# A change to a kernel

A Trainium2 kernel in raw Bass. Each change is traced through the code before it is run; then its result is given, and at the end why.

## The inputs

From the reference program:

~~~python
kernel_name = 'mk_decoder_postln_d1_seqx_r8_eb86b8'
~~~

The reference program's inputs, by name, type and shape:

~~~text
x: float32 [8, 128, 512]
ctx_4096: float32 [8, 128, 512]
mask_1x1xSxS2_ff0: float32 [1, 1, 128, 128]
L0_attn_w_in: float32 [1284, 512]
L0_attn_conv_w: float32 [768, 4]
L0_attn_conv_b: float32 [768]
L0_attn_A_log: float32 [4]
L0_attn_D: float32 [4]
L0_attn_dt_bias: float32 [4]
L0_attn_w_out: float32 [512, 512]
L0_attn_ln1_w: float32 [512]
L0_attn_ln2_w: float32 [512]
L0_attn_gate_w: float32 [1792, 512]
L0_attn_up_w: float32 [1792, 512]
L0_attn_down_w: float32 [512, 1792]
L0_xattn_Wq: float32 [4096, 512]
L0_xattn_Wk: float32 [1024, 512]
L0_xattn_Wv: float32 [1024, 512]
L0_xattn_Wo: float32 [512, 4096]
L0_xattn_q_norm_w: float32 [128]
L0_xattn_k_norm_w: float32 [128]
L0_ffn_router_w: float32 [4, 512]
L0_ffn_A: float32 [4, 16, 512]
L0_ffn_B: float32 [4, 512, 16]
~~~

## The kernel

This version passes the check below. Parts that the changes do not touch are left out, as marked.

~~~python
from contextlib import ExitStack
import concourse.bass as bass
from concourse import mybir
B, L, DM = 8, 128, 512
P = 128
KT = DM // P
HALF = 4
NTOK = HALF * L
NH, DSTATE, DCONV = 4, 128, 4
NCONV = 6
NPIECE = NCONV + NH
INTER = 1792
MLP_IT = INTER // (2 * P)
GROUPS, GH, HD = 8, 4, 128
NE, RANK = 4, 16
EPS = 1e-5
LORA_SCALE = 4.0
ATANH_TERMS = 8
def build_program(nc, x, ctx_t, mask, consts, fold_in, chan, rows, w_dt, w_in, w_out, w_gu, w_dn,
# ... lines 20 to 25 left out
    X = mybir.AxisListType.X
    ctx = ExitStack()
    with ctx:
        def sb(where, name, shape, dt=fp32):
            return where.enter_context(nc.sbuf_tensor(name, shape, dt))
        def sem(name):
            return ctx.enter_context(nc.semaphore(name))
# ... lines 33 to 36 left out
        res = sb(ctx, "res", [P, B, DM])
# ... lines 38 to 46 left out
        xn = sb(ctx, "xn", [P, 2, DM])
        junk = sb(ctx, "junk", [P, DM], bf16)
        stat = sb(ctx, "stat", [P, 32])
        var = sb(ctx, "var", [P, 48])
        rstd = sb(ctx, "rstd", [P, 48])
        lnb = sb(ctx, "lnb", [P, B])
        bst = sb(ctx, "bst", [P, 2, 6])
        mv = sb(ctx, "mv", [P, 48, 2])
        with ExitStack() as m:
            row_sb = sb(m, "row_sb", [P, 2 * DM + 3 * NH])
# ... lines 57 to 62 left out
            dt_sb = sb(m, "dt_sb", [P, B * NH])
# ... lines 64 to 70 left out
            zt = sb(m, "zt", [P, NH, B * L])
# ... lines 72 to 78 left out
        ctx_hi = sb(ctx, "ctx_hi", [P, KT, B * L], f32r)
        ctx_lo = sb(ctx, "ctx_lo", [P, KT, B * L], f32r)
        with ExitStack() as m:
            h_hi = sb(m, "h_hi", [P, 2, B * L], f32r)
            h_lo = sb(m, "h_lo", [P, 2, B * L], f32r)
            sg = sb(m, "sg", [P, 2, NTOK])
            hb = sb(m, "hb", [P, 2, NTOK])
            xre = sb(m, "xre", [P, B, DM])
        with ExitStack() as m:
# ... lines 88 to 99 left out
            qv = sb(m, "qv", [P, 2 * GH, HALF])
            qr = sb(m, "qr", [P, 2 * GH, HALF])
            nmax = sb(m, "nmax", [P, 2, GH])
            psum_ = sb(m, "psum_", [P, 2, GH])
            prec = sb(m, "prec", [P, 2, GH])
            ra_sb = sb(m, "ra_sb", [P, KT, NE + NE * RANK])
# ... lines 106 to 113 stand in the diff
            gsum = sb(m, "gsum", [P, B])
            midt = sb(m, "midt", [NE * RANK, B, P])
            mr = sb(m, "mr", [P, B])
            fold = sb(m, "fold", [P, P])
            qpart = sb(m, "qpart", [P, 2, GH * 16])
            with ExitStack() as early:
                q2 = sb(early, "q2", [P, 2, NTOK])
                q2t = sb(early, "q2t", [P, NTOK])
            x2t = sb(m, "x2t", [P, 2, KT, P])
            mid = sb(m, "mid", [P, B, NE, RANK])
        bank = [ctx.enter_context(nc.psum_tensor(f"bank{i}", [P, 512], fp32)) for i in range(8)]
        ld_x = [sem(f"ld_x{b}") for b in range(B)]
# ... lines 126 to 137 left out
        n_ssq, n_var, n_rstd, n_x = sem("n_ssq"), sem("n_var"), sem("n_rstd"), sem("n_x")
        n_t, n_hi, n_lo, n_bn, n_mv = sem("n_t"), sem("n_hi"), sem("n_lo"), sem("n_bn"), sem("n_mv")
        n_b, vlo_done = sem("n_b"), sem("vlo_done")
# ... lines 141 to 171 left out
        kt_mm, kt_ev = sem("kt_mm"), sem("kt_ev")
        s_mm, s_done, max_done, p_exp, p_rec, p_norm = (sem("s_mm"), sem("s_done"), sem("max_done"),
                                                        sem("p_exp"), sem("p_rec"), sem("p_norm"))
        pt_mm, pthi_done, ptlo_done = sem("pt_mm"), sem("pthi_done"), sem("ptlo_done")
        pv_mm, othi_done, otlo_done = sem("pv_mm"), sem("othi_done"), sem("otlo_done")
        d_mm, d_add = sem("d_mm"), sem("d_add")
# ... lines 178 to 183 stand in the diff
        WKV_COL = 0
        WQ_COL = [1024, 1536, 3072, 3584]
        OUT_BANK = [6, 6, 6, 6, 6, 7, 6, 7]
# ... lines 187 to 192 stand in the diff
            return raw_b[:, (p - 4) * 512:(p - 3) * 512] if 4 <= p < 8 else raw_a[:, p % 8 * 512:(p % 8 + 1) * 512]
        @block.sync
        def _(sp_eng):
            def load_x(b):
                sp_eng.dma_start(res[:, b, :], x[b]).then_inc(ld_x[b], 16)
            def load_win(p):
# ... lines 199 to 203 left out
            sp_eng.dma_start(row_sb[:, 0:DM], rows[0:DM].partition_broadcast(P)).then_inc(ld_small[1], 16)
# ... lines 205 to 210 left out
            sp_eng.dma_start(row_sb[:, DM:], rows[DM:].partition_broadcast(P)).then_inc(ld_small[5], 16)
# ... lines 212 to 246 left out
            sp_eng.wait_ge(n_x, 16)
# ... lines 248 to 264 left out
            sp_eng.wait_ge(n_x, 24)
            sp_eng.dma_start(mask_sb[:, :], mask).then_inc(ld_small[4], 16)
            sp_eng.dma_start(ra_sb[:, :, :], w_ra).then_inc(ld_lora[0], 16)
            sp_eng.dma_start(bl_sb[:, :], w_b).then_inc(ld_lora[1], 16)
# ... lines 269 to 280 left out
            for b in range(B):
                sp_eng.wait_ge(n_x, 33 + b)
                sp_eng.dma_start(out[b], res[:, b, :]).then_inc(st_out, 16)
            sp_eng.wait_ge(st_out, 16 * B)
        @block.tensor
        def _(pe):
            mm = nc.tensor.matmul
# ... lines 288 to 291 left out
            def norm_t(i, banks):
                pe.wait_ge(n_x, i + 1)
# ... lines 294 to 333 left out
            def ssm1(b):
# ... lines 335 to 342 left out
                mm(bank[2][:, :], strict, md[:, b % 2, :, :], start=True, stop=True).then_inc(cum_mm, 1)
                if b >= 2:
                    pe.wait_ge(att_done, b - 1)
                mm(bank[3 + b % 2][:, :], xbc[:, n, 1, tok], xbc[:, n, 2:6, tok], start=True, stop=True).then_inc(sc_mm, 1)
            def ssm2(b):
# ... lines 348 to 351 left out
                mm(bank[5][:, :], xtok[:, b % 2, :], att[:, :, :], start=True, stop=True).then_inc(y_mm, 1)
# ... lines 353 to 459 left out
            def mlp_step(c):
                first, last = (isinstance(c, int) and c == x for x in (0, MLP_IT - 1))
# ... lines 462 to 507 left out
            def qs_step(g, n):
# ... lines 509 to 512 left out
                mm(bank[7][:, 0:GH * 16], fold[:, :], qpart[:, n, :], start=True, stop=True).then_inc(qs_mm, 1)
# ... lines 514 to 519 left out
            def s_step(g, jj):
# ... lines 521 to 524 left out
                if not (isinstance(g, int) and t_i == 0):
                    pe.wait_ge(s_done, t_i)
# ... lines 527 to 531 left out
            def pt_step(g, jj):
                t_i = 8 * g + jj
                pe.wait_ge(p_norm, t_i + 1)
                if not (isinstance(g, int) and t_i == 0):
                    pe.wait_ge(ptlo_done, t_i)
                for h in range(GH):
                    t = nc.tensor.transpose(bank[4][:, h * L:(h + 1) * L], pb[:, jj % 2, h, :], ident)
                t.then_inc(pt_mm, 1)
            def pv_step(g, jj):
                t_i = 8 * g + jj
                pe.wait_ge(ptlo_done, t_i + 1)
                if not (isinstance(g, int) and t_i == 0):
                    pe.wait_ge(otlo_done, t_i)
# ... lines 545 to 547 left out
            def d_step(g, jj):
                t_i = 8 * g + jj
                pe.wait_ge(otlo_done, t_i + 1)
                if not (isinstance(g, int) and t_i == 0):
                    pe.wait_ge(d_add, t_i)
                for h in range(GH):
                    hs = slice(h * L, (h + 1) * L)
                    c0 = WO_COL[h]
                    if jj == 0:
                        pe.wait_ge(wo_l, 4 * g + h + 1)
                    t = mm3(bank[6][:, :], ot_hi[:, hs], ot_lo[:, hs], w_hi[:, c0:c0 + 512],
                            w_lo[:, c0:c0 + 512], h == 0, h == GH - 1)
                t.then_inc(d_mm, 1)
            def slot(g, jj, lead=True, before=True):
# ... lines 562 to 568 left out
                else:
                    kt_step(pg, pn)
                    if lead:
                        q_step(g + 1, n, 0)
                s_step(*((g, jj + 1) if j < 3 else (pg, 4 * pn)))
                pt_step(g, jj)
                if before:
                    d_step(*((g, jj - 1) if jj else (g - 1, 7)))
# ... lines 577 to 588 left out
            mm(bank[7][:, 0:48], fold[:, :], qpart[:, 0, 0:48], start=True, stop=True).then_inc(qsa_mm, 1)
# ... lines 590 to 592 left out
            mm(bank[7][:, 48:64], fold[:, :], qpart[:, 0, 48:64], start=True, stop=True).then_inc(qs_mm, 1)
            s_step(0, 0)
            slot(0, 0, before=False)
            with pe.Fori(0, GROUPS - 1) as g:
                for jj in range(1, 8):
                    slot(g, jj)
                slot(g + 1, 0)
            def lora_in(b):
# ... lines 601 to 609 stand in the diff
                pe.wait_ge(n_x, i + 1)
                if i >= 26:
                    pe.wait_ge(f_x2t, i - 25)
                for k in range(KT):
                    t = nc.tensor.transpose(tb[i % 2][:, k * P:(k + 1) * P], res[:, i - 24, k * P:(k + 1) * P],
                                            ident)
# ... lines 616 to 647 stand in the diff
                slot(last, jj, lead=False)
            pe.wait_ge(kt_ev, 2 * GROUPS)
# ... lines 650 to 670 stand in the diff
            A = nc.scalar.activation
            def square(i):
                if i < 8:
                    act.wait_ge(ld_x[i], 16)
                else:
                    act.wait_ge(o_add, i - 7)
                if i >= 1:
                    act.wait_ge(n_ssq, i)
                A(junk[:, :], res[:, i % 8, :], ACT.Square, accum_out=stat[:, i:i + 1]).then_inc(n_ssq, 1)
            def norm_hi(i, banks):
                act.wait_ge(n_t, i + 1)
                b = i % 8
                A(act_hi[:, :, b * L:(b + 1) * L], banks[i % 2][:, :].rearrange("p (k n) -> p k n", k=KT),
                  ACT.Copy).then_inc(n_hi, 1)
            def win_hi(p):
                act.wait_ge(ld_win[p % 8], 16 * (p // 8 + 1))
                A(w_hi[:, p * 512:(p + 1) * 512], mamba_raw(p), ACT.Copy).then_inc(win_h, 1)
# ... lines 688 to 695 left out
            A(wdt_hi[:, :], wdt_raw[:, :], ACT.Copy).then_inc(dt_w, 1)
# ... lines 697 to 699 left out
            A(a2[:, :], row_sb[:, 2 * DM:2 * DM + NH], ACT.Exp).then_inc(setup_a, 1)
# ... lines 701 to 703 left out
            def in_evac(f):
                n, p = order[f]
                act.wait_ge(in_mm, f + 1)
                if p < NCONV:
# ... lines 708 to 712 left out
                    A(pre[:, q % 2, :, DCONV - 1:], bank[f % 2][:, :].rearrange("p (s n) -> p s n", s=HALF),
                      ACT.Copy)
                    if q >= 3:
                        act.wait_ge(conv_out, q - 2)
                    A(cbuf[:, q % 3, :], bank[f % 2][:, :], ACT.Identity,
                      bias=cw[:, NCONV * DCONV + p:NCONV * DCONV + p + 1],
                      scale=cw[:, p * DCONV + DCONV - 1:p * DCONV + DCONV]).then_inc(conv_ev, 1)
                else:
# ... lines 721 to 723 left out
                    A(th[:, 0, :], bank[f % 2][:, :], ACT.Tanh, scale=0.5).then_inc(z_th, 1)
            def conv_tanh(q):
# ... lines 726 to 728 left out
                A(th[:, 1 + q % 2, :], cbuf[:, q % 3, :], ACT.Tanh).then_inc(conv_th, 1)
            def dt_evac(n):
# ... lines 731 to 733 left out
                A(dt_row[:, :], bank[6][0:NH, :], ACT.Copy).then_inc(dt_ev, 1)
            def dt_exp(n):
                act.wait_ge(dt_a, n + 1)
                A(sp[:, 2, :], sp[:, 1, :], ACT.Exp).then_inc(dt_exp_done, 1)
            def x_evac(b):
# ... lines 739 to 741 left out
                A(xtok[:, b % 2, :], bank[7][:, 0:P], ACT.Copy).then_inc(xt_ev, 1)
# ... lines 743 to 751 left out
            def y_split(b):
# ... lines 753 to 755 left out
                A(y_hi[:, b % 4, :, :], yb[:, b % 2, :, :], ACT.Copy).then_inc(yhi_done, 1)
# ... lines 757 to 812 left out
            def wout_hi(k):
# ... lines 814 to 816 left out
                A(w_hi[:, OUT_COL + k * 512:OUT_COL + (k + 1) * 512], raw_b[:, k * 512:(k + 1) * 512],
                  ACT.Copy).then_inc(wout_h, 1)
# ... lines 819 to 833 left out
            def gu_hi(c, i):
# ... lines 835 to 839 left out
                A(w_hi[:, GU_COL + i * 512:GU_COL + (i + 1) * 512], raw_a[:, i * 512:(i + 1) * 512],
                  ACT.Copy).then_inc(gu_h, 1)
            def dn_hi(c, i):
# ... lines 843 to 845 left out
                A(w_hi[:, DN_COL + i * 512:DN_COL + (i + 1) * 512], raw_b[:, i * 512:(i + 1) * 512],
                  ACT.Copy).then_inc(dn_h, 1)
# ... lines 848 to 867 left out
            def silu(c, m_i):
# ... lines 869 to 871 left out
                A(sg[:, m_i % 2, :], bank[(2, 4)[m_i % 2]][:, :], ACT.Silu).then_inc(silu_done, 1)
            def h_split(c, m_i):
# ... lines 874 to 877 left out
                A(h_hi[:, k, n * NTOK:(n + 1) * NTOK], hb[:, m_i % 2, :], ACT.Copy).then_inc(hhi_done, 1)
            def ctx_split(i):
                act.wait_ge(ld_ctx[i % 2], 16 * (i // 2 + 1))
                if i == 0:
                    act.wait_ge(o_mm, 8)
                    act.wait_ge(n_x, 16)
                A(ctx_hi[:, i // 2, i % 2 * 512:(i % 2 + 1) * 512],
                  raw_b[:, 1024 + i % 2 * 512:1536 + i % 2 * 512], ACT.Copy).then_inc(cx_h, 1)
            def mlp_step(c):
                first, last = (isinstance(c, int) and c == x for x in (0, MLP_IT - 1))
# ... lines 888 to 909 left out
            def wkv_hi(g, i):
# ... lines 911 to 915 left out
                A(w_hi[:, WKV_COL + i * 512:WKV_COL + (i + 1) * 512], raw_b[:, i * 512:(i + 1) * 512],
                  ACT.Copy).then_inc(wkv_h, 1)
            def wq_hi(g, h):
# ... lines 919 to 923 left out
                A(w_hi[:, WQ_COL[h]:WQ_COL[h] + 512], raw_a[:, h * 512:(h + 1) * 512],
                  ACT.Copy).then_inc(wq_h, 1)
# ... lines 926 to 937 left out
            def q_evac(g, n, h):
# ... lines 939 to 942 left out
                A(q2[:, h % 2, :], bank[(5 * n + h) % 2][:, :], ACT.Square).then_inc(qsq_done, 1)
                if not (isinstance(g, int) and 8 * g + 4 * n < 8):
                    act.wait_ge(s_mm, 8 * g + 4 * n - 4)
                A(q_t[:, n, h, :], bank[(5 * n + h) % 2][:, :], ACT.Copy).then_inc(q_ev, 1)
            def kv_evac(g, n, j):
# ... lines 948 to 957 left out
                A(v_hi[:, n, j, :], kv_bank(g, n, j)[:, HD:2 * HD], ACT.Copy).then_inc(vhi_done, 1)
            def kt_evac(g, n):
# ... lines 960 to 965 left out
                A(k_t[:, n, :], bank[(5 * n + 4) % 2][:, :], ACT.Copy, scale=qk_w[:, 0:1]).then_inc(kt_ev, 1)
            def softmax_exp(g, jj):
                t_i = 8 * g + jj
                act.wait_ge(max_done, t_i + 1)
                for h in range(GH):
                    t = A(pb[:, jj % 2, h, :], pb[:, jj % 2, h, :], ACT.Exp, bias=nmax[:, jj % 2, h:h + 1],
                          accum_out=psum_[:, jj % 2, h:h + 1])
                t.then_inc(p_exp, 1)
            def pt_evac(g, jj):
# ... lines 975 to 977 left out
                A(pt_hi[:, :], bank[4][:, :], ACT.Copy).then_inc(pthi_done, 1)
            def ot_evac(g, jj):
# ... lines 980 to 982 left out
                A(ot_hi[:, :], bank[5][:, :], ACT.Copy).then_inc(othi_done, 1)
            def slot(g, jj, lead=True, refill=True):
# ... lines 985 to 991 left out
                else:
                    kt_evac(pg, pn)
                    if lead:
# ... lines 995 to 1007 left out
            def ln_apply(i):
                act.wait_ge(n_b, i - 15)
                A(res[:, i - 16, :], res[:, i - 16, :], ACT.Identity, bias=lnb[:, i - 16:i - 15],
                  scale=rstd[:, i:i + 1]).then_inc(n_x, 1)
# ... lines 1012 to 1029 left out
            with act.Fori(0, GROUPS - 1) as g:
# ... lines 1031 to 1033 left out
            def x2_evac(b):
                act.wait_ge(n_t, 25 + b)
                if b >= 2:
                    act.wait_ge(ra_mm, b - 1)
                A(x2t[:, b % 2, :, :], tb[b % 2][:, :].rearrange("p (k n) -> p k n", k=KT), ACT.Copy)\
                    .then_inc(f_x2t, 1)
            def last_norm(b):
                act.wait_ge(n_rstd, 33 + b)
                act.wait_ge(mr_done, b + 1)
                A(res[:, b, :], res[:, b, :], ACT.Identity, bias=mr[:, b:b + 1], scale=rstd[:, 32 + b:33 + b])\
# ... lines 1044 to 1077 stand in the diff
            TT = nc.gpsimd.tensor_tensor
            def lo(dst, src, hi, done):
                TT(dst, src, f32(hi), ALU.subtract).then_inc(done, 1)
            def rsqrt(i):
                pool.wait_ge(n_var, i + 1)
                TT(rstd[:, i:i + 1], var[:, i:i + 1], pow_m[:, 0:1], ALU.pow).then_inc(n_rstd, 1)
            def win_rest(p):
                pool.wait_ge(win_h, p + 1)
                s = slice(p * 512, (p + 1) * 512)
# ... lines 1087 to 1089 left out
            for i in range(4):
                rsqrt(i)
# ... lines 1092 to 1096 left out
            TT(diag_d[:, :, :], d2[:, :].unsqueeze(2).to_broadcast([P, NH, L]),
               ident.unsqueeze(1).to_broadcast([P, NH, L]), ALU.mult).then_inc(diag_done, 1)
            TT(qk_w[:, :], chan_sb[:, nq:nq + 1], chan_sb[:, nq + 1:nq + 2], ALU.mult).then_inc(setup_p, 1)
            for p in range(2, 6):
                win_rest(p)
            def decay_in(b):
# ... lines 1103 to 1108 left out
                TT(md[:, b % 2, :, :], dt_sb[:, b * NH:(b + 1) * NH].unsqueeze(2).to_broadcast([P, NH, L]),
                   tri_half.unsqueeze(1).to_broadcast([P, NH, L]), ALU.mult).then_inc(md_done, 1)
            def decay_out(b):
                pool.wait_ge(exp_done, b + 1)
                TT(em[:, b % 2, :, :], em[:, b % 2, :, :], md[:, b % 2, :, :], ALU.mult).then_inc(em_done, 1)
# ... lines 1114 to 1116 left out
            for i in range(4, 8):
                rsqrt(i)
# ... lines 1119 to 1121 left out
            def wout_rest(k):
                pool.wait_ge(wout_h, k + 1)
                s = slice(OUT_COL + k * 512, OUT_COL + (k + 1) * 512)
# ... lines 1125 to 1141 left out
            def gu_rest(c, i):
                pool.wait_ge(gu_h, 4 * c + i + 1)
                s = slice(GU_COL + i * 512, GU_COL + (i + 1) * 512)
# ... lines 1145 to 1168 left out
            def add_x(b):
                pool.wait_ge(ld_xre[b // HALF], 16)
                pool.wait_ge(n_x, 9 + b)
                TT(res[:, b, :], res[:, b, :], xre[:, b, :], ALU.add).then_inc(x_add, 1)
            def mlp_step(c):
                first, last = (isinstance(c, int) and c == x for x in (0, MLP_IT - 1))
# ... lines 1175 to 1197 left out
            def wq_rest(g, h):
                pool.wait_ge(wq_h, 4 * g + h + 1)
                s = slice(WQ_COL[h], WQ_COL[h] + 512)
                lo(w_lo[:, s], raw_a[:, h * 512:(h + 1) * 512], w_hi[:, s], wq_l)
            def wo_rest(g, h):
                pool.wait_ge(wo_h, 4 * g + h + 1)
                s = slice(WO_COL[h], WO_COL[h] + 512)
# ... lines 1205 to 1209 left out
            def q_rsqrt(g, n):
                u = 2 * g + n
                pool.wait_ge(qv_done, u + 1)
                if not (isinstance(g, int) and u < 2):
                    pool.wait_ge(s_done, 4 * u - 4)
                TT(qr[:, 4 * n:4 * n + 4, :].rearrange("p h j -> p (h j)"),
                   qv[:, 4 * n:4 * n + 4, :].rearrange("p h j -> p (h j)"), pow_m[:, 0:4 * HALF], ALU.pow)\
                    .then_inc(qr_done, 1)
            def q_rsqrt_part(ready, h0, h1, done):
                pool.wait_ge(ready, 1)
                TT(qr[:, h0:h1, :].rearrange("p h j -> p (h j)"), qv[:, h0:h1, :].rearrange("p h j -> p (h j)"),
                   pow_m[:, 0:(h1 - h0) * HALF], ALU.pow).then_inc(done, 1)
            def k_rsqrt(g, n):
# ... lines 1223 to 1225 left out
                TT(kv[:, 2, :], kv[:, 1, :], pow_m[:, 0:HALF], ALU.pow).then_inc(kr_done, 1)
            def p_scale(g, jj):
                pool.wait_ge(p_rec, 8 * g + jj + 1)
                TT(pb[:, jj % 2, :, :], pb[:, jj % 2, :, :],
                   prec[:, jj % 2, :].unsqueeze(2).to_broadcast([P, GH, L]), ALU.mult).then_inc(p_norm, 1)
# ... lines 1231 to 1247 left out
            for i in range(16, 24):
                rsqrt(i)
# ... lines 1250 to 1260 left out
            with pool.Fori(0, GROUPS - 1) as g:
                for jj in range(1, 8):
                    slot(g, jj)
                slot(g + 1, 0, refill=False)
            last = GROUPS - 1
            for jj in range(1, 4):
                slot(last, jj, refill=False)
                rsqrt(23 + jj)
# ... lines 1269 to 1276 stand in the diff
            V = nc.vector
            TT, STT, TS = V.tensor_tensor, V.scalar_tensor_tensor, V.tensor_scalar
            count = [0]
            def link(ins):
                count[0] += 1
                ins.then_inc(vch, 1)
                dve.wait_ge(vch, count[0])
            def lo(dst, src, hi, done):
                TT(dst, src, f32(hi), ALU.subtract).then_inc(done, 1)
            def rms_var(i):
                dve.wait_ge(n_ssq, i + 1)
                TS(var[:, i:i + 1], stat[:, i:i + 1], 1.0 / DM, EPS, ALU.mult, ALU.add).then_inc(n_var, 1)
            def rms_x(i):
# ... lines 1290 to 1294 left out
                STT(xn[:, i % 2, :], res[:, i % 8, :], rstd[:, i:i + 1],
                    row_sb[:, i // 8 * DM:(i // 8 + 1) * DM], ALU.mult, ALU.mult).then_inc(n_x, 1)
# ... lines 1297 to 1302 left out
            V.memset(pre[:, :, :, :], 0.0).then_inc(setup_v, 1)
            V.memset(pow_m[:, :], -0.5).then_inc(setup_v, 1)
# ... lines 1305 to 1316 left out
            TT(wdt_lo[:, :], wdt_raw[:, :], f32(wdt_hi[:, :]), ALU.subtract).then_inc(dt_w, 1)
            dve.wait_ge(ld_small[2], 16)
            dve.wait_ge(ld_small[5], 16)
            TS(cw[:, :], chan_sb[:, 0:NCONV * DCONV + NCONV], 0.5, None, ALU.mult)
            TS(d2[:, :], row_sb[:, 2 * DM + NH:2 * DM + 2 * NH], 0.5, None, ALU.mult).then_inc(setup_v, 1)
            norm_lo(3, nb)
            dve.wait_ge(setup_a, 1)
            TS(a2[:, :], a2[:, :], -2.0, None, ALU.mult)
            V.tensor_copy(sp[:, 6, 0:NH], row_sb[:, 2 * DM + 2 * NH:2 * DM + 3 * NH]).then_inc(setup_v, 1)
            def conv(q, beside=None):
# ... lines 1327 to 1329 left out
                for k in (2, 1, 0):
                    t = STT(c, pre[:, q % 2, :, k:k + L], cw[:, p * DCONV + k:p * DCONV + k + 1], c,
                            ALU.mult, ALU.add)
                    if k == 0:
                        t.then_inc(conv_c, 1)
                    elif k == 1 and beside:
# ... lines 1336 to 1340 left out
                    else:
                        link(t)
            def conv_silu(q):
                dve.wait_ge(conv_th, q + 1)
                STT(xbc[:, q // NCONV, q % NCONV, :], th[:, 1 + q % 2, :], 1.0, cbuf[:, q % 3, :],
                    ALU.add, ALU.mult).then_inc(conv_out, 1)
# ... lines 1347 to 1352 left out
            def dt_in(n):
                dve.wait_ge(dt_t, n + 1)
                bias = sp[:, 6, 0:NH].unsqueeze(1).to_broadcast([P, HALF, NH])
# ... lines 1356 to 1360 left out
                V.tensor_copy(sp[:, 1, :], sp[:, 3, :]).then_inc(dt_a, 1)
# ... lines 1362 to 1373 left out
            def att_mul(b):
# ... lines 1375 to 1382 left out
                TT(att[:, :, :], att[:, :, :], diag_d[:, :, :], ALU.add).then_inc(att_done, 1)
            def y_out(b):
# ... lines 1385 to 1388 left out
                TT(yb[:, b % 2, :, :], zt[:, :, b * L:(b + 1) * L],
                   bank[5][:, :].rearrange("p (h n) -> p h n", h=NH), ALU.mult).then_inc(y1_done, 1)
            def add_res(i, b, o):
                dve.wait_ge(o_mm, i + 1)
                TT(res[:, b, :], res[:, b, :], bank[o][:, :], ALU.add).then_inc(o_add, 1)
# ... lines 1394 to 1478 left out
            norm_lo(11, tb)
            rms_x(13)
            add_res(7, 7, OUT_BANK[7])
            rms_var(15)
            norm_lo(12, tb)
# ... lines 1484 to 1499 stand in the diff
                cs = slice(i % 2 * 512, (i % 2 + 1) * 512)
                lo(ctx_lo[:, i // 2, cs], raw_b[:, 1024 + i % 2 * 512:1536 + i % 2 * 512],
                   ctx_hi[:, i // 2, cs], cx_l)
            def v_rest(g, n, j):
                i = 8 * g + 4 * n + j
# ... lines 1505 to 1508 left out
                V.tensor_copy(kraw[:, j, :], kv_bank(g, n, j)[:, 0:HD]).then_inc(kraw_done, 1)
            def mlp_step(c):
                first, last = (isinstance(c, int) and c == x for x in (0, MLP_IT - 1))
                for m_i in range(4):
# ... lines 1513 to 1516 left out
                    TT(hb[:, m_i % 2, :], sg[:, m_i % 2, :], bank[(3, 5)[m_i % 2]][:, :], ALU.mult)\
# ... lines 1518 to 1527 left out
                for b in range(B):
# ... lines 1529 to 1534 left out
                    if last:
                        dve.wait_ge(o_add, 9 + 8 * c + b)
                        ln_stats(16 + b)
                        if b >= 1:
                            ln_bias(15 + b)
# ... lines 1540 to 1547 left out
            def k_var(g, n):
# ... lines 1549 to 1551 left out
                TS(kv[:, 1, :], kv[:, 0, :], 1.0 / HD, EPS, ALU.mult, ALU.add).then_inc(kvar_done, 1)
            def k_norm(g, n):
                dve.wait_ge(kr_done, 2 * g + n + 1)
                dve.wait_ge(kraw_done, 8 * g + 4 * n + 4)
                TT(kraw[:, :, :], kraw[:, :, :], kv[:, 2, :].unsqueeze(2).to_broadcast([P, HALF, HD]), ALU.mult)\
                    .then_inc(kn_done, 1)
            def q_part(g, n, h):
# ... lines 1559 to 1562 left out
                V.transpose(q2t[:, :], q2[:, h % 2, :]).then_inc(qtr_done, 1)
                dve.wait_ge(qtr_done, i + 1)
                V.tensor_reduce(qpart[:, n, h * 16:(h + 1) * 16], q2t[:, :].rearrange("p (t d) -> p t d", d=32),
                                X, ALU.add).then_inc(qp_done, 1)
            def q_var(g, n):
# ... lines 1568 to 1571 left out
                for tb in range(4):
                    rows_ = slice(32 * tb, 32 * tb + 32)
                    t = TS(qv[rows_, 4 * n:4 * n + 4, :].rearrange("p h j -> p (h j)"),
                           bank[7][rows_, 0:GH * 16].rearrange("p (c t) -> p c t", t=4)[:, :, tb],
                           HD * EPS, None, ALU.add)
                t.then_inc(qv_done, 1)
            def q_var_part(ready, h0, h1, done):
                dve.wait_ge(ready, 1)
                for tb in range(4):
                    rows_ = slice(32 * tb, 32 * tb + 32)
                    t = TS(qv[rows_, h0:h1, :].rearrange("p h j -> p (h j)"),
                           bank[7][rows_, h0 * 16:h1 * 16].rearrange("p (c t) -> p c t", t=4)[:, :, tb],
                           HD * EPS, None, ALU.add)
                t.then_inc(done, 1)
            def softmax_max(g, jj):
# ... lines 1587 to 1592 left out
                for h in range(GH):
                    t = STT(pb[:, jj % 2, h, :], bank[3][:, h * L:(h + 1) * L], qr[:, 4 * n + h, j:j + 1],
                            mask_sb[:, :], ALU.mult, ALU.add)
                t.then_inc(s_done, 1)
                dve.wait_ge(s_done, t_i + 1)
                V.tensor_reduce(nmax[:, jj % 2, :], pb[:, jj % 2, :, :], X, ALU.max, negate=True)\
                    .then_inc(max_done, 1)
            def softmax_rec(g, jj):
                dve.wait_ge(p_exp, 8 * g + jj + 1)
                V.reciprocal(prec[:, jj % 2, :], psum_[:, jj % 2, :]).then_inc(p_rec, 1)
# ... lines 1603 to 1605 left out
            def ot_rest(g, jj):
                dve.wait_ge(othi_done, 8 * g + jj + 1)
                lo(ot_lo[:, :], bank[5][:, :], ot_hi[:, :], otlo_done)
            def add_out(g, jj):
                t_i = 8 * g + jj
                dve.wait_ge(d_mm, t_i + 1)
                TT(res[:, jj, :], res[:, jj, :], bank[6][:, :], ALU.add).then_inc(d_add, 1)
            def slot(g, jj, lead=True, before=True):
# ... lines 1614 to 1630 left out
                else:
                    pt_rest(g, jj)
                    softmax_max(*turn)
                    if lead:
                        q_part(g + 1, n, 0)
                if before:
                    add_out(*((g, jj - 1) if jj else (g - 1, 7)))
# ... lines 1638 to 1644 stand in the diff
            norm_lo(21, (bank[4], bank[5]))
            q_part(0, 0, 0)
            k_norm(0, 0)
            norm_lo(22, (bank[4], bank[5]))
            q_part(0, 0, 1)
            norm_lo(23, (bank[4], bank[5]))
# ... lines 1651 to 1654 left out
            dve.wait_ge(n_x, 24)
# ... lines 1656 to 1659 left out
            with dve.Fori(0, GROUPS - 1) as g:
                for jj in range(1, 8):
                    slot(g, jj)
                slot(g + 1, 0)
            def ln2(i):
                b = i % 8
                dve.wait_ge(n_rstd, i + 1)
# ... lines 1667 to 1710 stand in the diff
            link(t)
            for e in range(NE):
                if e:
                    t = V.memset(cmp_m[:, 0, e, 0:e], 1.0)
                if e < NE - 1:
                    t = V.memset(cmp_m[:, 1, e, e + 1:NE], 1.0)
# ... lines 1717 to 1740 stand in the diff
                dve.wait_ge(d_add, 8 * last + b + 1)
# ... lines 1742 to 1765 stand in the diff
            last_mean(7)
_OUT = ((B, L, DM), "float32")
def kernel(x, ctx_4096, mask_1x1xSxS2_ff0, L0_attn_w_in, L0_attn_conv_w, L0_attn_conv_b, L0_attn_A_log,
           L0_attn_D, L0_attn_dt_bias, L0_attn_w_out, L0_attn_ln1_w, L0_attn_ln2_w, L0_attn_gate_w,
           L0_attn_up_w, L0_attn_down_w, L0_xattn_Wq, L0_xattn_Wk, L0_xattn_Wv, L0_xattn_Wo,
           L0_xattn_q_norm_w, L0_xattn_k_norm_w, L0_ffn_router_w, L0_ffn_A, L0_ffn_B):
# ... lines 1772 to 1783 left out
    w_q = pieces(L0_xattn_Wq, P).reshape(GROUPS, GH, P, 512).transpose(0, 2, 1, 3).reshape(GROUPS, P, 2048)
    wk, wv = (a(w).reshape(GROUPS, HD, KT, P).transpose(0, 3, 2, 1) for w in (L0_xattn_Wk, L0_xattn_Wv))
    w_o = a(L0_xattn_Wo).T.reshape(GROUPS, GH, HD, DM).transpose(0, 2, 1, 3).reshape(GROUPS, P, 2048)
# ... lines 1787 to 1789 left out
    arrays = {
        "x": a(x),
        "ctx_t": a(ctx_4096).reshape(B * L, KT, P).transpose(1, 2, 0),
# ... lines 1793 to 1802 left out
        "w_out": a(L0_attn_w_out).T.reshape(NH, P, DM).transpose(1, 0, 2).reshape(P, NH * DM),
        "w_gu": w_gu.transpose(0, 3, 1, 2, 4).reshape(MLP_IT, P, 2048),
        "w_dn": a(L0_attn_down_w).T.reshape(MLP_IT, 2, P, DM).transpose(0, 2, 1, 3).reshape(MLP_IT, P, 1024),
        "w_q": w_q,
        "w_kv": np.concatenate([wk, wv], 3).reshape(GROUPS, P, 1024),
        "w_o": w_o,
        "w_ra": np.concatenate([a(L0_ffn_router_w), a(L0_ffn_A).reshape(NE * RANK, DM)], 0)
                  .reshape(NE + NE * RANK, KT, P).transpose(2, 1, 0),
        "w_b": a(L0_ffn_B).transpose(0, 2, 1).reshape(NE * RANK, DM),
# ... lines 1812 to 1820 left out
~~~

## The check

Each version is built for the chip and then run in the instruction-level simulator with its race detector on. The run must end, and the outputs must be finite and agree with the reference within bounds. A version can fail by a data race, a semaphore race, a deadlock, NaN or inf, wrong values, a read of memory that it has not written, or a refusal by the build. The simulator fills memory that was never written with NaN and refuses most reads of bytes that still belong to an earlier tile.

## Change 1, to the kernel above

~~~diff
--- before.py
+++ after.py
@@ -106,8 +106,9 @@
             bl_sb = sb(m, "bl_sb", [NE * RANK, DM])
             cmp_m = sb(m, "cmp_m", [P, 2, NE, NE])
             lg = sb(m, "lg", [P, B, NE])
-            c1 = sb(m, "c1", [P, B, NE, NE])
-            c2 = sb(m, "c2", [P, B, NE, NE])
+            dif = sb(m, "dif", [P, B, NE, NE])
+            beat = sb(m, "beat", [P, B, NE, 2, NE])
+            asum = sb(m, "asum", [P, 2, 3])
             rank_t = sb(m, "rank_t", [P, B, NE])
             lmax = sb(m, "lmax", [P, B])
             ge = sb(m, "ge", [P, B, NE])
@@ -178,6 +179,8 @@
         f_x2t, ra_mm, lg_done, f_exp, mid_done = (sem("f_x2t"), sem("ra_mm"), sem("lg_done"),
                                                   sem("f_exp"), sem("mid_done"))
         mt_mm, mt_ev, dl_mm, dl_add, mr_done = sem("mt_mm"), sem("mt_ev"), sem("dl_mm"), sem("dl_add"), sem("mr_done")
+        dl_cp, dl_pool, a_sum, a_mean, a_ssq = (sem("dl_cp"), sem("dl_pool"), sem("a_sum"), sem("a_mean"),
+                                                sem("a_ssq"))
         block = ctx.enter_context(nc.Block())
         OUT_COL = 0
         DN_COL, GU_COL = 2048, 3072
@@ -187,6 +190,18 @@
         WQ_SLOT = {1: (0, 1), 3: (2,), 4: (3,)}
         WO_COL = [2048, 2560, 4096, 4608]
         RAC = NE + NE * RANK
+        GATES = [(0, 4), (4, 7), (7, 8)]
+        RA_BANK = [2, 7, 3]
+        DL_BANK = [4, 5, 6, 4, 5, 6, 4, 5]
+        BY_ACT = (0, 2)
+        def gates_of(b):
+            return 0 if b < 4 else 1 if b < 7 else 2
+        def ra_bank(i):
+            return bank[RA_BANK[i]][:, 0:(GATES[i][1] - GATES[i][0]) * RAC].rearrange("p (b c) -> p b c", c=RAC)
+        def dl_freed(b):
+            if b in BY_ACT:
+                return dl_cp, BY_ACT.index(b) + 1
+            return dl_add, sum(x not in BY_ACT for x in range(b + 1))
         def kv_bank(g, n, j):
             return bank[2 + j % 2] if isinstance(g, int) and g == n == 0 else bank[2]
         def mamba_raw(p):
@@ -601,9 +616,12 @@
                 if b == 0:
                     pe.wait_ge(ld_lora[0], 16)
                 pe.wait_ge(f_x2t, b + 1)
-                o = bank[(2, 7)[b // 4]]
+                if b == 7:
+                    pe.wait_ge(s_done, 8 * GROUPS)
+                i = gates_of(b)
+                o, c = bank[RA_BANK[i]], b - GATES[i][0]
                 for k in range(KT):
-                    t = mm(o[:, b % 4 * RAC:(b % 4 + 1) * RAC], x2t[:, b % 2, k, :], ra_sb[:, k, :],
+                    t = mm(o[:, c * RAC:(c + 1) * RAC], x2t[:, b % 2, k, :], ra_sb[:, k, :],
                            start=(k == 0), stop=(k == KT - 1))
                 t.then_inc(ra_mm, 1)
             def f_norm_t(i):
@@ -616,32 +634,30 @@
                 t.then_inc(n_t, 1)
             def mt_step(i):
                 pe.wait_ge(mid_done, i + 1)
-                for b in range(4 * i, 4 * i + 4):
-                    t = nc.tensor.transpose(bank[(2, 7)[i]][0:NE * RANK, b % 4 * P:(b % 4 + 1) * P],
+                b0, b1 = GATES[i]
+                for b in range(b0, b1):
+                    t = nc.tensor.transpose(bank[RA_BANK[i]][0:NE * RANK, (b - b0) * P:(b - b0 + 1) * P],
                                             mid[:, b, :, :].rearrange("p e r -> p (e r)"), ident)
                 t.then_inc(mt_mm, 1)
             def dl_step(b):
+                pe.wait_ge(mt_ev, gates_of(b) + 1)
                 if b == 0:
                     pe.wait_ge(ld_lora[1], 16)
-                    pe.wait_ge(s_done, 8 * GROUPS)
                     pe.wait_ge(ptlo_done, 8 * GROUPS)
-                pe.wait_ge(mt_ev, b // 4 + 1)
-                if b >= 2:
-                    pe.wait_ge(dl_add, b - 1)
-                mm(bank[3 + b % 2][:, :], midt[:, b, :], bl_sb[:, :], start=True, stop=True)\
-                    .then_inc(dl_mm, 1)
+                elif b == 1:
+                    pe.wait_ge(otlo_done, 8 * GROUPS)
+                elif b == 2:
+                    pe.wait_ge(d_add, 8 * GROUPS)
+                else:
+                    pe.wait_ge(*dl_freed(b - 3))
+                mm(bank[DL_BANK[b]][:, :], midt[:, b, :], bl_sb[:, :], start=True, stop=True).then_inc(dl_mm, 1)
             def last_slot(jj, fill):
-                if jj == 4:
-                    d_step(last, 3)
                 if jj < 7:
                     s_step(last, jj + 1)
-                pt_step(last, jj)
                 for step, b in fill:
                     step(b)
-                if jj > 4:
-                    d_step(last, jj - 1)
-                if jj == 7:
-                    mt_step(0)
+                pt_step(last, jj)
+                d_step(last, jj - 1)
                 pv_step(last, jj)
             last = GROUPS - 1
             for jj in range(1, 4):
@@ -650,21 +666,26 @@
             pe.wait_ge(q_ev, 8 * GROUPS)
             pe.wait_ge(qv_done, 2 * GROUPS)
             last_slot(4, ((f_norm_t, 24), (f_norm_t, 25)))
-            last_slot(5, ((lora_in, 0), (f_norm_t, 26), (lora_in, 1), (f_norm_t, 27)))
-            last_slot(6, ((lora_in, 2), (lora_in, 3), (f_norm_t, 28)))
-            last_slot(7, ((lora_in, 4), (f_norm_t, 29)))
-            dl_step(0)
+            last_slot(5, ((lora_in, 0), (lora_in, 1), (f_norm_t, 26)))
+            last_slot(6, ((lora_in, 2), (f_norm_t, 27)))
+            last_slot(7, ((lora_in, 3), (f_norm_t, 28)))
+            lora_in(4)
+            f_norm_t(29)
+            d_step(last, 7)
+            mt_step(0)
+            f_norm_t(30)
             lora_in(5)
-            d_step(last, 7)
-            dl_step(1)
-            f_norm_t(30)
             lora_in(6)
             f_norm_t(31)
+            dl_step(0)
             lora_in(7)
+            dl_step(1)
             dl_step(2)
             dl_step(3)
             mt_step(1)
-            for b in range(4, 8):
+            dl_step(4)
+            mt_step(2)
+            for b in range(5, 8):
                 dl_step(b)
         @block.scalar
         def _(act):
@@ -1044,34 +1065,65 @@
                     .then_inc(n_x, 1)
             def gate_exp(i):
                 act.wait_ge(lg_done, i + 1)
-                A(ge[:, 4 * i:4 * i + 4, :], ge[:, 4 * i:4 * i + 4, :], ACT.Exp).then_inc(f_exp, 1)
+                tl = slice(*GATES[i])
+                A(ge[:, tl, :], ge[:, tl, :], ACT.Exp).then_inc(f_exp, 1)
             def mt_evac(i):
                 act.wait_ge(mt_mm, i + 1)
-                A(midt[:, 4 * i:4 * i + 4, :], bank[(2, 7)[i]][0:NE * RANK, :].rearrange("p (b n) -> p b n", b=4),
+                b0, b1 = GATES[i]
+                A(midt[:, b0:b1, :], bank[RA_BANK[i]][0:NE * RANK, 0:(b1 - b0) * P].rearrange("p (b n) -> p b n", n=P),
                   ACT.Copy).then_inc(mt_ev, 1)
+            def ln2_apply(i):
+                act.wait_ge(n_b, 9 + i - 27)
+                A(res[:, i - 24, :], res[:, i - 24, :], ACT.Identity, bias=lnb[:, i - 24:i - 23],
+                  scale=rstd[:, i:i + 1]).then_inc(n_x, 1)
+            def dl_copy(k):
+                act.wait_ge(dl_mm, BY_ACT[k] + 1)
+                A(xn[:, k, :], bank[DL_BANK[BY_ACT[k]]][:, :], ACT.Copy).then_inc(dl_cp, 1)
+            def dl_stats(k):
+                b = BY_ACT[k]
+                act.wait_ge(dl_pool, k + 1)
+                if k:
+                    act.wait_ge(a_ssq, k)
+                A(junk[:, :], res[:, b, :], ACT.Identity, accum_out=asum[:, k, 0:1]).then_inc(a_sum, 1)
+                act.wait_ge(a_sum, k + 1)
+                A(asum[:, k, 1:2], asum[:, k, 0:1], ACT.Copy, scale=-1.0 / DM).then_inc(a_mean, 1)
+                act.wait_ge(a_mean, k + 1)
+                A(junk[:, :], res[:, b, :], ACT.Square, bias=asum[:, k, 1:2], accum_out=asum[:, k, 2:3])\
+                    .then_inc(a_ssq, 1)
             last = GROUPS - 1
             for jj in range(1, 4):
                 slot(last, jj, lead=False, refill=False)
-            def last_slot(jj, tiles):
+            def last_slot(jj, apply, tiles):
+                if apply is not None:
+                    ln2_apply(apply)
+                for b in tiles:
+                    x2_evac(b)
                 pt_evac(last, jj)
                 if jj < 7:
                     softmax_exp(last, jj + 1)
-                for b in tiles:
-                    x2_evac(b)
-                if jj == 7:
-                    mt_evac(0)
+                else:
+                    gate_exp(0)
+                    ln2_apply(29)
                 ot_evac(last, jj)
-            last_slot(4, (0, 1))
-            last_slot(5, (2, 3))
-            last_slot(6, (4,))
-            gate_exp(0)
-            last_slot(7, (5,))
+            last_slot(4, None, (0, 1))
+            last_slot(5, None, (2,))
+            last_slot(6, 27, (3,))
+            last_slot(7, 28, (4,))
+            x2_evac(5)
+            ln2_apply(30)
+            mt_evac(0)
             x2_evac(6)
+            ln2_apply(31)
             x2_evac(7)
             gate_exp(1)
-            last_norm(0)
+            dl_copy(0)
+            dl_stats(0)
+            gate_exp(2)
+            dl_copy(1)
             mt_evac(1)
-            for b in range(1, B):
+            mt_evac(2)
+            dl_stats(1)
+            for b in range(B):
                 last_norm(b)
         @block.gpsimd
         def _(pool):
@@ -1269,8 +1321,18 @@
             for jj in range(4, 8):
                 if jj < 7:
                     p_scale(last, jj + 1)
-                rsqrt(23 + jj)
-            for i in range(31, 40):
+                if jj > 4:
+                    rsqrt(22 + jj)
+            def dl_sum(k):
+                pool.wait_ge(dl_cp, k + 1)
+                b = BY_ACT[k]
+                TT(res[:, b, :], res[:, b, :], xn[:, k, :], ALU.add).then_inc(dl_pool, 1)
+            rsqrt(30)
+            rsqrt(31)
+            dl_sum(0)
+            rsqrt(32)
+            dl_sum(1)
+            for i in range(33, 40):
                 rsqrt(i)
         @block.vector
         def _(dve):
@@ -1484,16 +1546,17 @@
             rms_x(14)
             def ln_stats(i):
                 b = i % 8
-                if i >= 18:
-                    dve.wait_ge(n_mv, i - 17)
-                V.bn_stats(bst[:, i % 2, :], res[:, b, :]).then_inc(n_bn, 1)
-                dve.wait_ge(n_bn, i - 15)
-                V.bn_aggr(mv[:, i, :], bst[:, i % 2, :]).then_inc(n_mv, 1)
-                dve.wait_ge(n_mv, i - 15)
+                n = i - 15 - sum(32 + x < i for x in BY_ACT)
+                if n >= 3:
+                    dve.wait_ge(n_mv, n - 2)
+                V.bn_stats(bst[:, n % 2, :], res[:, b, :]).then_inc(n_bn, 1)
+                dve.wait_ge(n_bn, n)
+                V.bn_aggr(mv[:, i, :], bst[:, n % 2, :]).then_inc(n_mv, 1)
+                dve.wait_ge(n_mv, n)
                 TS(var[:, i:i + 1], mv[:, i, 1:2], EPS, None, ALU.add).then_inc(n_var, 1)
             def ln_bias(i):
                 dve.wait_ge(n_rstd, i + 1)
-                STT(lnb[:, i - 16:i - 15], mv[:, i, 0:1], -1.0, rstd[:, i:i + 1], ALU.mult, ALU.mult)\
+                STT(lnb[:, i % 8:i % 8 + 1], mv[:, i, 0:1], -1.0, rstd[:, i:i + 1], ALU.mult, ALU.mult)\
                     .then_inc(n_b, 1)
             def ctx_rest(i):
                 dve.wait_ge(cx_h, i + 1)
@@ -1638,7 +1701,8 @@
                 softmax_rec(*turn)
                 if j == 2:
                     q_var(pg, pn)
-                ot_rest(g, jj)
+                if lead or jj < 3:
+                    ot_rest(g, jj)
             norm_lo(20, (bank[4], bank[5]))
             ln_bias(23)
             k_var(0, 0)
@@ -1667,44 +1731,49 @@
                 TS(res[:, b, :], res[:, b, :], mv[:, i, 0:1], rstd[:, i:i + 1], ALU.subtract, ALU.mult).then_inc(n_x, 1)
             def last_mean(b):
                 dve.wait_ge(n_rstd, 33 + b)
+                if b in BY_ACT:
+                    TT(mr[:, b:b + 1], asum[:, BY_ACT.index(b), 1:2], rstd[:, 32 + b:33 + b], ALU.mult)\
+                        .then_inc(mr_done, 1)
+                    return
                 STT(mr[:, b:b + 1], mv[:, 32 + b, 0:1], -1.0, rstd[:, 32 + b:33 + b], ALU.mult, ALU.mult)\
                     .then_inc(mr_done, 1)
             def gates_rank(i):
-                tl = slice(4 * i, 4 * i + 4)
-                ps = bank[(2, 7)[i]][:, 0:4 * RAC].rearrange("p (b c) -> p b c", b=4)
-                dve.wait_ge(ra_mm, 4 * i + 4)
-                link(V.tensor_copy(lg[:, tl, :], ps[:, :, 0:NE]))
-                own = lg[:, tl, :].unsqueeze(3).to_broadcast([P, 4, NE, NE])
-                other = lg[:, tl, :].unsqueeze(2).to_broadcast([P, 4, NE, NE])
-                TT(c1[:, tl, :, :], other, own, ALU.is_ge)
-                link(TT(c2[:, tl, :, :], other, own, ALU.is_gt))
-                TT(c1[:, tl, :, :], c1[:, tl, :, :], cmp_m[:, 0, :, :].unsqueeze(1).to_broadcast([P, 4, NE, NE]),
-                   ALU.mult)
-                link(TT(c2[:, tl, :, :], c2[:, tl, :, :],
-                        cmp_m[:, 1, :, :].unsqueeze(1).to_broadcast([P, 4, NE, NE]), ALU.mult))
-                link(TT(c1[:, tl, :, :].rearrange("p b e f -> p (b e f)"), c1[:, tl, :, :].rearrange("p b e f -> p (b e f)"),
-                        c2[:, tl, :, :].rearrange("p b e f -> p (b e f)"), ALU.add))
+                b0, b1 = GATES[i]
+                tl, nb_ = slice(b0, b1), b1 - b0
+                dve.wait_ge(ra_mm, b1)
+                link(V.tensor_copy(lg[:, tl, :], ra_bank(i)[:, :, 0:NE]))
+                own = lg[:, tl, :].unsqueeze(3).to_broadcast([P, nb_, NE, NE])
+                other = lg[:, tl, :].unsqueeze(2).to_broadcast([P, nb_, NE, NE])
+                TT(dif[:, tl, :, :], other, own, ALU.subtract)
+                link(V.tensor_reduce(lmax[:, tl], lg[:, tl, :], X, ALU.max))
+                for x, op in ((0, ALU.is_ge), (1, ALU.is_gt)):
+                    t = STT(beat[:, tl, :, x, :], dif[:, tl, :, :], 0.0,
+                            cmp_m[:, x, :, :].unsqueeze(1).to_broadcast([P, nb_, NE, NE]), op, ALU.mult)
+                link(t)
                 V.tensor_reduce(rank_t[:, tl, :].rearrange("p b e -> p (b e)"),
-                                c1[:, tl, :, :].rearrange("p b e f -> p (b e) f"), X, ALU.add)
-                link(V.tensor_reduce(lmax[:, tl], lg[:, tl, :], X, ALU.max))
-                TT(ge[:, tl, :], lg[:, tl, :], lmax[:, tl].unsqueeze(2).to_broadcast([P, 4, NE]), ALU.subtract)\
+                                beat[:, tl, :, :, :].rearrange("p b e t f -> p (b e) (t f)"), X, ALU.add)
+                TT(ge[:, tl, :], lg[:, tl, :], lmax[:, tl].unsqueeze(2).to_broadcast([P, nb_, NE]), ALU.subtract)\
                     .then_inc(lg_done, 1)
             def gates_mid(i):
-                tl = slice(4 * i, 4 * i + 4)
-                ps = bank[(2, 7)[i]][:, 0:4 * RAC].rearrange("p (b c) -> p b c", b=4)
+                b0, b1 = GATES[i]
+                tl, nb_ = slice(b0, b1), b1 - b0
                 dve.wait_ge(f_exp, i + 1)
                 fl = ge[:, tl, :].rearrange("p b e -> p (b e)")
                 link(STT(fl, rank_t[:, tl, :].rearrange("p b e -> p (b e)"), 1.5, fl, ALU.is_lt, ALU.mult))
                 link(V.tensor_reduce(gsum[:, tl], ge[:, tl, :], X, ALU.add))
                 link(V.reciprocal(gsum[:, tl], gsum[:, tl]))
-                link(TS(gsum[:, tl], gsum[:, tl], LORA_SCALE, None, ALU.mult))
-                link(TT(ge[:, tl, :], ge[:, tl, :], gsum[:, tl].unsqueeze(2).to_broadcast([P, 4, NE]), ALU.mult))
-                TT(mid[:, tl, :, :], ps[:, :, NE:].rearrange("p b (e r) -> p b e r", e=NE),
-                   ge[:, tl, :].unsqueeze(3).to_broadcast([P, 4, NE, RANK]), ALU.mult).then_inc(mid_done, 1)
+                link(STT(ge[:, tl, :], ge[:, tl, :], LORA_SCALE,
+                         gsum[:, tl].unsqueeze(2).to_broadcast([P, nb_, NE]), ALU.mult, ALU.mult))
+                TT(mid[:, tl, :, :], ra_bank(i)[:, :, NE:].rearrange("p b (e r) -> p b e r", e=NE),
+                   ge[:, tl, :].unsqueeze(3).to_broadcast([P, nb_, NE, RANK]), ALU.mult).then_inc(mid_done, 1)
             def add_delta(b):
                 dve.wait_ge(dl_mm, b + 1)
-                TT(res[:, b, :], res[:, b, :], bank[3 + b % 2][:, :], ALU.add).then_inc(dl_add, 1)
-                dve.wait_ge(dl_add, b + 1)
+                TT(res[:, b, :], res[:, b, :], bank[DL_BANK[b]][:, :], ALU.add).then_inc(dl_add, 1)
+                dve.wait_ge(dl_add, dl_freed(b)[1])
+            def act_var(k):
+                dve.wait_ge(a_ssq, k + 1)
+                i = 32 + BY_ACT[k]
+                TS(var[:, i:i + 1], asum[:, k, 2:3], 1.0 / DM, EPS, ALU.mult, ALU.add).then_inc(n_var, 1)
             for e in range(NE):
                 V.memset(cmp_m[:, 0, e, :], 0.0)
                 t = V.memset(cmp_m[:, 1, e, :], 0.0)
@@ -1717,24 +1786,28 @@
             link(t)
             last = GROUPS - 1
             def last_slot(jj):
-                b = jj - 1
+                ot_rest(last, jj - 1)
                 if jj == 4:
-                    add_out(last, b)
+                    ln2(26)
                 if jj < 7:
                     softmax_max(last, jj + 1)
                 else:
-                    gates_mid(0)
+                    dve.wait_ge(d_add, 8 * last + 6)
+                    ln_stats(29)
+                    gates_rank(0)
                 pt_rest(last, jj)
+                if jj > 4 and jj < 7:
+                    dve.wait_ge(d_add, 8 * last + jj - 1)
+                    ln_stats(22 + jj)
                 if jj < 7:
                     softmax_rec(last, jj + 1)
-                if jj > 4:
-                    add_out(last, b)
-                dve.wait_ge(d_add, 8 * last + b + 1)
-                ln_stats(24 + b)
-                ot_rest(last, jj)
-                ln2(24 + b)
-                if jj == 6:
-                    gates_rank(0)
+                else:
+                    gates_mid(0)
+                    ln_bias(29)
+                    ot_rest(last, 7)
+                add_out(last, jj - 1)
+                if jj > 4 and jj < 7:
+                    ln_bias(22 + jj)
             for jj in range(1, 4):
                 slot(last, jj, lead=False)
                 b = jj - 1
@@ -1742,24 +1815,29 @@
                 ln_stats(24 + b)
                 if b:
                     ln2(23 + b)
-            ln2(26)
             for jj in range(4, 8):
                 last_slot(jj)
-            add_delta(0)
+            dve.wait_ge(d_add, 8 * last + 7)
+            ln_stats(30)
+            ln_bias(30)
             add_out(last, 7)
             dve.wait_ge(d_add, 8 * GROUPS)
             ln_stats(31)
-            ln_stats(32)
-            ln2(31)
+            ln_bias(31)
+            gates_rank(1)
+            gates_mid(1)
+            gates_rank(2)
+            act_var(0)
+            gates_mid(2)
             add_delta(1)
             ln_stats(33)
             last_mean(0)
-            gates_rank(1)
-            add_delta(2)
-            ln_stats(34)
+            act_var(1)
+            add_delta(3)
             last_mean(1)
-            gates_mid(1)
-            for b in range(3, B):
+            ln_stats(35)
+            last_mean(2)
+            for b in range(4, B):
                 add_delta(b)
                 ln_stats(32 + b)
                 last_mean(b - 1)
~~~

### Trace

**Step 1. Hunks in order.**
- SBUF: `c1`, `c2` become `dif`, `beat` [P,8,4,2,4] and `asum` [P,2,3].
- Five semaphores: `dl_cp`, `dl_pool`, `a_sum`, `a_mean`, `a_ssq`.
- Tables: `GATES`, `RA_BANK` (2,7,3), `DL_BANK` (4,5,6 in turn), `BY_ACT` (0,2), `ra_bank`, `dl_freed`.
- PE: `lora_in`, `mt_step`, `dl_step`, `last_slot` and the tail order.
- ACT: sliced `gate_exp`/`mt_evac`; new `ln2_apply`, `dl_copy`, `dl_stats`; new order.
- Pool: `rsqrt` moved, `dl_sum` added.
- DVE: `ln_stats` count, `lnb` index, `ot_rest` delayed by one tile, gates rewritten, `act_var`, `last_mean`, tail order.

**Step 2. Space.** `c1`+`c2` took 1024 B per partition. The new tiles take 512+1024+24 = 1560 B, so growth is 536 B. The total cannot be formed from the printed lines, nor can the semaphore total.

**Step 3. `ln_stats` counts.** `n = i - 15 - sum(32 + x < i ...)`. i=16 gives 1, i=31 gives 16, i=33 gives 17, i=35 gives 18, i=39 gives 22. Calls run 24..31, 33, 35..39, so each call's `n_bn` and `n_mv` value is n. Slot `bst[n%2]` is guarded by `n_mv` n-2. For `n_var`: ln_stats(31) makes 32, act_var(0) 33, ln_stats(33) 34, act_var(1) 35, ln_stats(35) 36. Each matches `rsqrt(i)` waiting for i+1 and reading column i. All increments come from DVE. Exact.

**Step 4. `n_b`, `lnb`, `n_x`.** ln_bias(16..23) bring `n_b` to 8, and ln_bias(27..31) make 9..13. `act.wait_ge(n_b, 9 + i - 27)` agrees. Column `i % 8` is 3..7 for 27..31, the same as `i-24`. Could ACT's `n_x` increment for 27 overtake DVE's for 26? ln_bias(27) stands behind ln2(26) and several DVE waits, and ACT waits on its `n_b`. The Vector queue is strict FIFO per the Trainium skill's TensorE page, and a full loop through Pool lies between. So 27 precedes 28. ln2_apply(31) makes 32 and last_norm(0) makes 33, as the store expects.

**Step 5. Attention tail, does it block?** Let l = 8*last.
- PE slot 4: s(5), norm 24, 25, pt(4), d(3), pv(4). d(3) needs `otlo_done` l+4. DVE's slot(3) skips it by `if lead or jj < 3`, and last_slot(4) begins with ot_rest(3), whose `othi_done` comes from ACT slot 3. Met.
- Slot 5: norm 26 needs ln2(26), which is in DVE slot 4. ln_stats(27) needs `d_add` l+4 from add_out(3). ln_bias(27) needs rsqrt(27), which Pool runs after p_scale(6); that needs softmax_rec(6), earlier on DVE. Met.
- Slot 6: PE norm 27 needs ACT ln2_apply(27), first in ACT slot 6. x2_evac(3) needs `n_t` 28 and `ra_mm` 2, both issued before PE's pt(6).
- Slot 7: gates_rank(0) needs `ra_mm` 4, and lora 3 heads PE slot 7. pt_rest(7) follows it. ACT runs x2_evac(4), pt_evac(7), gate_exp(0), ln2_apply(29), ot_evac(7); DVE runs pt_rest(7), gates_mid(0), ln_bias(29), ot_rest(7). `n_b` 11 is raised before ot_rest, so no cycle.

**Step 6. LoRA tail.** PE: lora 4, norm 29, d7, mt0, norm 30, lora 5, 6, norm 31, dl0, lora 7, dl1, 2, 3, mt1, dl4, mt2, dl5..7. d7 needs add_out(6), the end of DVE slot 7. Norm 30 needs ln2_apply(30), after x2_evac(5); it waits for nothing later on PE. lora 6 needs x2_evac(6), behind mt_evac(0), whose mt0 is issued. dl3 needs `dl_cp` 1, and before it gate_exp(1) needs `ra_mm` 7, reached by lora 6. gate_exp(2) needs `ra_mm` 8 from lora 7, before dl1. dl_copy(1) needs `dl_mm` 3, before mt1. dl4 needs `mt_ev` 2 and `dl_add` 1. add_delta(1) sits behind act_var(0), needing `a_ssq` 1, and gates_mid(2), needing `f_exp` 3. ACT gives both before mt_evac(1). mt2 then lets mt_evac(2) and dl_stats(1) run, and act_var(1) is met. Pool's dl_sum(1) waits behind rsqrt(32), fed by act_var(0). No cycle.

**Step 7. PSUM banks.** `dl_freed`: b=3 waits `dl_cp` 1 (bank 4), b=4 `dl_add` 1 (bank 5), b=5 `dl_cp` 2 (bank 6), b=6 `dl_add` 2, b=7 `dl_add` 3. add_delta raises 1, 2, 3 for b=1, 3, 4. First uses wait for `ptlo_done`, `otlo_done` and `d_add` at 64. lora 7 writes bank 3 only after `s_done` 64. Does PE write bank 7 while DVE reads it? gates_rank(1) waits `ra_mm` 7 and lora 7 goes to bank 3; mt1 waits `mid_done` 2. Disjoint. `tb` is defined in unseen lines, but its use and its `f_x2t` wait are unchanged.

**Step 8. Residual rows 0 and 2.** dl_copy writes `xn`, last read by transposes long before `dl_mm`. dl_sum writes `res[:, b]` after `dl_cp`, which follows `dl_mm` b+1, hence after PE's norm transpose of that row; matmuls complete in program order. ACT reads after `dl_pool`. GpSimd touches only SBUF, and each core keeps its own partitions.

**Step 9. Statistics on ACT.** The sum goes to `asum[...,0]`, then `a_sum` wait, scale -1/DM into column 1, `a_mean` wait, then Square with that bias into column 2. `junk` reuse is ordered by `a_sum`, `a_mean` and, for k=1, `a_ssq` 1. The accumulator adds fp32 results per the Trainium skill's activation tables page, so bf16 `junk` costs nothing. `psum_` is reused across the loop with no clear, so accum_out overwrites. var = ssq/DM + EPS and mr = -mean*rstd are right. last_mean(0) and (2) stand behind their act_var.

**Step 10. Gates.** `dif` = other - own; (dif >= 0)*cmp0 and (dif > 0)*cmp1 equal the old comparisons. The reduce over `(t f)` has t stride 4 and f stride 1, eight contiguous values. `dif` is unlinked, but the linked reduce follows it in the same queue. `rank_t` is unlinked, yet gates_mid waits `f_exp`, raised after `lg_done`, a later DVE instruction. LORA_SCALE folded with gsum gives the same product. All slices of `ge`, `mid` and `midt` are written before they are read.

**Step 11. Is the new STT legal?** It has three free dims [nb,4,4] with an immediate. Destination strides are 32, 8, 1, so b and e merge. The mask is stride 0 over b with e,f contiguous, merging to two. `dif` is fully contiguous. Every operand thus fits two free dims if simplified. The Trainium skill does not state this instruction's dimension limit. That remains a residual risk.

**Step 12. Weighing.** No race, cycle or wrong count was found. The riskiest new access is Pool's in-place sum into `res[:, b, :]`, closed by `pool.wait_ge(dl_cp, k + 1)` behind `act.wait_ge(dl_mm, BY_ACT[k] + 1)`. What remains uncertain is the STT pattern and the unseen space and semaphore totals. The forecast is a pass.

Verdict before the run: it passes the check (chance of passing: 84 in 100).

### Result

The version passed the check. It also gave the right result on a Trainium2 chip.

## Why change 1 passed

A near version failed with a data race:

~~~text
RaceCondition: Single-core race (core 0)
READ(res) without proper synchronization with prior op WRITE(res) which is DVE instruction #1273, but this READ is only synchronized with DVE instructions through #1272.
Prior Instruction I-5363 : DVE TensorTensor wait:S[d_mm]>=62 out=[dt.float32@res_set+2560:[[4096, 128], [1, 512]]] in=[dt.float32@res_set+2560:[[4096, 128], [1, 512]], dt.float32@bank6_set:[[512, 128], [1, 512]]] op=AluOpType.add  update:S[d_add]++1
Current Instruction I-5369 : DVE BNStats wait:S[n_mv]>=12 out=[dt.float32@bst_set+6:[[12, 128], [1, 6]]] in=[dt.float32@res_set+2560:[[4096, 128], [1, 512]]]  update:S[n_bn]++1
~~~

From that version to this one:

~~~diff
--- before.py
+++ after.py
@@ -1547,10 +1547,11 @@
             def ln_stats(i):
                 b = i % 8
-                if i >= 18:
-                    dve.wait_ge(n_mv, i - 17)
-                V.bn_stats(bst[:, i % 2, :], res[:, b, :]).then_inc(n_bn, 1)
-                dve.wait_ge(n_bn, i - 15)
-                V.bn_aggr(mv[:, i, :], bst[:, i % 2, :]).then_inc(n_mv, 1)
-                dve.wait_ge(n_mv, i - 15)
+                n = i - 15 - sum(32 + x < i for x in BY_ACT)
+                if n >= 3:
+                    dve.wait_ge(n_mv, n - 2)
+                V.bn_stats(bst[:, n % 2, :], res[:, b, :]).then_inc(n_bn, 1)
+                dve.wait_ge(n_bn, n)
+                V.bn_aggr(mv[:, i, :], bst[:, n % 2, :]).then_inc(n_mv, 1)
+                dve.wait_ge(n_mv, n)
                 TS(var[:, i:i + 1], mv[:, i, 1:2], EPS, None, ALU.add).then_inc(n_var, 1)
             def ln_bias(i):
@@ -1792,8 +1793,10 @@
                     softmax_max(last, jj + 1)
                 else:
+                    dve.wait_ge(d_add, 8 * last + 6)
                     ln_stats(29)
                     gates_rank(0)
                 pt_rest(last, jj)
                 if jj > 4 and jj < 7:
+                    dve.wait_ge(d_add, 8 * last + jj - 1)
                     ln_stats(22 + jj)
                 if jj < 7:
~~~

The easiest break was `ln_stats(29)`. It reads row 5 of `res`, which `add_out(last, 5)` wrote on the same engine. In the near version, only `ln_bias(28)` and `ot_rest(last, 6)` stand between them on DVE, and no wait covers the add.

The message names this pair. `d_mm` >= 62 is 56+5+1, offset 2560 is 5*512, and `n_mv` >= 12 belongs to i = 29. The added `dve.wait_ge(d_add, 8 * last + 6)` waits for 62, the value that add reaches.

For rows 3 and 4 the passing version waits for 60 and 61. There `softmax_max` also runs first and waits on its own later `s_done`, which likely explains why the report starts at row 5. Slot 7 calls no `softmax_max`.

The `n` count is a second guard. The near version's `ln_stats(33)` would wait for `n_bn` 18 when only 17 increments exist: a hang, not run.

The deciding rule comes from the message: a DVE read after DVE's own write needs a wait or an explicit drain. The Trainium skill's VectorE page agrees that the DRAIN is no fence, but reports one intervening DVE op as removing the stale read. Two stand here, so the harm of this read on a chip is doubtful; the near version was not run there. Before the change, `dve.wait_ge(d_add, 8 * last + b + 1)` stood directly ahead of `ln_stats`.

The trace in hindsight. The forecast was right. Step 3 closed one real risk: 16 for i=31, 17 for 33, 18 for 35 and 22 for 39 recount correctly.

The row 5 hazard was not traced. Step 5 used `d_add` l+4 only to exclude a cycle, and step 8 treated rows 0 and 2 alone, so "No race" in step 12 was right without that pair examined.



The pass settles the doubts about the STT pattern in step 11 and about space and semaphore totals in step 2. The correct chip result shows the STT ran there. Step 7 left the definition of `tb` to unseen lines.

To carry over. When a change moves a DVE statistics read away from the DVE add that wrote its row, find for each row, the last included, the wait that covers that add; also recount semaphore targets computed from an index when some indices are no longer called.
